# A change to a kernel

A Trainium2 kernel in Tile. Each change is traced through the code before it is run; then its result is given, and at the end why.

## The inputs

From the reference program:

~~~python
kernel_name = 'mk_macaron_d2_jaxref_r8_cc1d8a'
~~~

The reference program's inputs, by name, type and shape:

~~~text
L0_attn_in_features: float32 [8, 512, 128]
L0_attn_W_q: float32 [128, 128]
L0_attn_W_k: float32 [128, 128]
L0_attn_W_v: float32 [128, 128]
L0_attn_W_o: float32 [128, 128]
L0_ffn_router_w: float32 [128, 8]
L0_ffn_router_b: float32 [8]
L0_ffn_W1: float32 [8, 128, 512]
L0_ffn_b1: float32 [8, 512]
L0_ffn_W2: float32 [8, 512, 128]
L0_ffn_b2: float32 [8, 128]
L1_attn_rms_mix_w: float32 [128]
L1_attn_rms_ffn_w: float32 [128]
L1_attn_Wg: float32 [128, 128]
L1_attn_bg: float32 [128]
L1_attn_Wv: float32 [128, 128]
L1_attn_bv: float32 [128]
L1_attn_Wd: float32 [128, 128]
L1_attn_bd: float32 [128]
L1_attn_W_gate: float32 [384, 128]
L1_attn_W_up: float32 [384, 128]
L1_attn_W_out: float32 [128, 384]
L1_ffn_weight: float32 [128, 128]
L1_ffn_bias: float32 [128]
~~~

## The kernel

This version passes the check below.

~~~python
from contextlib import ExitStack
import concourse.bass as bass
import concourse.tile as tile
from concourse import mybir
from concourse.bass import ts
from concourse._compat import with_exitstack
F32 = mybir.dt.float32
BF16 = mybir.dt.bfloat16
I32 = mybir.dt.int32
AF = mybir.ActivationFunctionType
ALU = mybir.AluOpType
AX = mybir.AxisListType
PSUM = bass.MemoryType.PSUM
P = 128
S = 512
NT = S // P
NE = 8
NFC = 4
NH, DK = 16, 8
NR = 4
FB = 32
NGF = 3
C_ID, C_WT, C_MASK, C_ONE, C_ALL = 0, 128, 160, 164, 168
V_MIX, V_FFN, V_BG, V_BV, V_BD, V_BQ = range(6)
@with_exitstack
def kernel_body(
    ctx: ExitStack,
    tc: tile.TileContext,
    x: bass.AP,
    w1: bass.AP,
    b1: bass.AP,
    w2: bass.AP,
    b2: bass.AP,
    rw: bass.AP,
    rb: bass.AP,
    wattn: bass.AP,
    wmix: bass.AP,
    wout: bass.AP,
    vecs: bass.AP,
    wq8: bass.AP,
    consts: bass.AP,
    rope: bass.AP,
    consts_bf: bass.AP,
    sel: bass.AP,
    out: bass.AP,
    stages: int = 6,
):
    nc = tc.nc
    nb = x.shape[1] // S
    scale = 1.0 / float(DK) ** 0.5
    cpool = ctx.enter_context(tc.tile_pool(name="const", bufs=1))
    xpool = ctx.enter_context(tc.tile_pool(name="xs", bufs=1))
    wk = ctx.enter_context(tc.tile_pool(name="wk", bufs=2))
    small = ctx.enter_context(tc.tile_pool(name="small", bufs=4))
    p_big = ctx.enter_context(tc.tile_pool(name="p_big", bufs=2, space=PSUM))
    p_acc = ctx.enter_context(tc.tile_pool(name="p_acc", bufs=2, space=PSUM))
    p_sm = ctx.enter_context(tc.tile_pool(name="p_sm", bufs=2, space=PSUM))
    X = []
    for b in range(nb):
        xt = xpool.tile([P, S], F32, tag=f"x{b}", name=f"x{b}")
        X.append(xt)
    def const(name, ap, dtype=F32):
        t = cpool.tile(list(ap.shape), dtype, tag=name, name=name)
        nc.sync.dma_start(out=t, in_=ap)
        return t
    nc.sync.dma_start(out=X[0], in_=x[:, ts(0, S)])
    cst = const("cst", consts)
    rw_s = const("rw_s", rw)
    rb_s = cpool.tile([P, NE], F32, tag="rb_s", name="rb_s")
    nc.sync.dma_start(out=rb_s, in_=rb.partition_broadcast(P))
    sel_s = const("sel_s", sel)
    b1_s = const("b1_s", b1)
    b2_s = const("b2_s", b2)
    w1_s, w2_s = [], []
    for e in range(NE):
        a = cpool.tile([P, NFC * P], F32, tag=f"w1_{e}", name=f"w1_{e}")
        nc.sync.dma_start(out=a, in_=w1[e])
        w1_s.append(a)
        a = cpool.tile([P, NFC, P], F32, tag=f"w2_{e}", name=f"w2_{e}")
        nc.scalar.dma_start(out=a, in_=w2[e].rearrange("(c p) d -> p c d", p=P))
        w2_s.append(a)
    for b in range(1, nb):
        nc.sync.dma_start(out=X[b], in_=x[:, ts(b, S)])
    rope_s = const("rope_s", rope)
    cbf = const("cbf", consts_bf, BF16)
    wattn_s = const("wattn_s", wattn)
    vec_s = const("vec_s", vecs)
    wq8_s = const("wq8_s", wq8)
    wmix_s = const("wmix_s", wmix)
    wout_s = const("wout_s", wout)
    cos, sin = rope_s[:, 0:S], rope_s[:, S : 2 * S]
    ident = cst[:, C_ID : C_ID + P]
    expert_rank = cst[:, C_WT : C_WT + NT * NE].rearrange("p (t e) -> p t e", e=NE)
    ident_bf, neg_nm, neg_mn = cbf[:, 0:P], cbf[:, P : 2 * P], cbf[:, 2 * P : 3 * P]
    wq_t, wqs_t, wk_t, wks_t, wv_t, wo_t = (wattn_s[:, ts(i, P)] for i in range(6))
    mean_w = cpool.tile([P, P], F32, tag="mean_w", name="mean_w")
    nc.gpsimd.memset(mean_w, 1.0 / P)
    mhalf = cpool.tile([P, NT], F32, tag="mhalf", name="mhalf")
    nc.gpsimd.memset(mhalf, -0.5)
    half_bq = cpool.tile([P, 1], F32, tag="half_bq", name="half_bq")
    nc.vector.tensor_scalar_mul(half_bq, vec_s[:, V_BQ : V_BQ + 1], 0.5)
    nstat = []
    for k in range(2):
        t = cpool.tile([P, NT, NR, P], F32, tag=f"nstat{k}", name=f"nstat{k}")
        nc.gpsimd.memset(t, 0.0)
        nstat.append(t)
    vpad = []
    for k in range(2):
        t = cpool.tile([P, NT * NH, 32], F32, tag=f"vpad{k}", name=f"vpad{k}")
        nc.gpsimd.memset(t, 0.0)
        nc.gpsimd.memset(t[:, :, DK : DK + 1], 1.0)
        vpad.append(t)
    def psum_row(name):
        return p_sm.tile([P, S], F32, tag="sm", name=name)
    def transposed(dst, src):
        nc.tensor.transpose(dst, src, ident)
    def rstd_rows(sq, eps, name):
        ms = psum_row(f"ms_{name}")
        for t in range(NT):
            nc.tensor.matmul(
                ms[:, t : t + 1], sq[:, ts(t, P)], mean_w[:, 0:1], start=True, stop=True
            )
        ve = small.tile([P, NT], F32, tag="ve", name=f"ve_{name}")
        nc.vector.tensor_scalar_add(ve, ms[:, 0:NT], eps)
        rs = small.tile([P, NT], F32, tag="rs", name=f"rs_{name}")
        nc.gpsimd.tensor_tensor(rs, ve, mhalf, ALU.pow)
        rows = psum_row(f"rr_{name}")
        for t in range(NT):
            nc.tensor.matmul(
                rows[:, ts(t, P)], rs[:, t : t + 1].to_broadcast([P, P]), ident,
                start=True, stop=True,
            )
        return rows
    def layernorm(b, name):
        mean = psum_row(f"mean_{name}")
        nc.tensor.matmul(mean, mean_w, X[b], start=True, stop=True)
        xc = wk.tile([P, S], F32, tag="xc", name=f"xc_{name}")
        nc.vector.tensor_tensor(xc, X[b], mean, ALU.subtract)
        sq = wk.tile([P, S], F32, tag="sq", name=f"sq_{name}")
        nc.scalar.activation(sq, xc, AF.Square)
        rows = rstd_rows(sq, 1e-5, name)
        u = wk.tile([P, S], F32, tag="u", name=f"u_{name}")
        nc.vector.tensor_tensor(u, xc, rows, ALU.mult)
        return u
    def bcast(t, n):
        return t.unsqueeze(2).to_broadcast([P, NT, n])
    def first_of_max(l, name):
        m = small.tile([P, NT], F32, tag="rt_m", name=f"m_{name}")
        nc.vector.tensor_reduce(m, l, AX.X, ALU.max)
        k = small.tile([P, NT, NE], F32, tag="rt_k", name=f"k_{name}")
        nc.vector.tensor_tensor(k, l, bcast(m, NE), ALU.is_equal)
        nc.vector.tensor_tensor(k, k, expert_rank, ALU.mult)
        km = small.tile([P, NT], F32, tag="rt_km", name=f"km_{name}")
        nc.vector.tensor_reduce(km, k, AX.X, ALU.max)
        oh = small.tile([P, NT, NE], F32, tag="rt_oh", name=f"oh_{name}")
        nc.vector.tensor_tensor(oh, expert_rank, bcast(km, NE), ALU.is_equal)
        return m, oh
    def moe_pre(b, s):
        name = f"{s}_{b}"
        u = layernorm(b, name)
        lp = psum_row(f"lp_{name}")
        for t in range(NT):
            nc.tensor.matmul(
                lp[:, ts(t, NE)], u[:, ts(t, P)], rw_s, start=True, stop=True
            )
        lg = small.tile([P, NT, NE], F32, tag="rt_l", name=f"lg_{name}")
        nc.vector.tensor_tensor(
            lg, lp[:, 0 : NT * NE].rearrange("p (t e) -> p t e", e=NE),
            rb_s.unsqueeze(1).to_broadcast([P, NT, NE]), ALU.add,
        )
        m1, oh1 = first_of_max(lg, f"a{name}")
        l2 = small.tile([P, NT, NE], F32, tag="rt_l", name=f"l2_{name}")
        nc.vector.scalar_tensor_tensor(l2, oh1, -3.0e38, lg, ALU.mult, ALU.add)
        m2, oh2 = first_of_max(l2, f"b{name}")
        ex = small.tile([P, NT], F32, tag="rt_e", name=f"ex_{name}")
        nc.vector.tensor_tensor(ex, m2, m1, ALU.subtract)
        nc.scalar.activation(ex, ex, AF.Exp)
        g1 = small.tile([P, NT], F32, tag="rt_g1", name=f"g1_{name}")
        nc.vector.tensor_scalar_add(g1, ex, 1.0)
        nc.vector.reciprocal(g1, g1)
        g2 = small.tile([P, NT], F32, tag="rt_g2", name=f"g2_{name}")
        nc.vector.tensor_tensor(g2, ex, g1, ALU.mult)
        nc.vector.tensor_tensor(oh1, oh1, bcast(g1, NE), ALU.mult)
        nc.vector.tensor_tensor(oh2, oh2, bcast(g2, NE), ALU.mult)
        c = small.tile([P, NT, NE], F32, tag="rt_c", name=f"c_{name}")
        nc.vector.tensor_tensor(c, oh1, oh2, ALU.add)
        cp = psum_row(f"cp_{name}")
        for t in range(NT):
            nc.tensor.matmul(
                cp[0:NE, ts(t, P)], c[:, t, :], ident, start=True, stop=True
            )
        ct = wk.tile([NE, S], F32, tag="ct", name=f"ct_{name}")
        nc.scalar.copy(ct, cp[0:NE, :])
        return u, ct
    def moe_main(b, s, state, hook):
        name = f"{s}_{b}"
        u, ct = state
        acc = p_acc.tile([P, S], F32, tag="acc", name=f"acc_{name}")
        nc.tensor.matmul(acc, b2_s, ct, start=True, stop=False)
        pend = None
        def second(e, hs):
            for fc in range(NFC):
                nc.tensor.matmul(
                    acc, w2_s[e][:, fc, :], hs[:, fc, :],
                    start=False, stop=(e == NE - 1 and fc == NFC - 1),
                )
        for e in range(NE):
            cb = psum_row(f"cb_{name}_{e}")
            nc.tensor.matmul(cb, sel_s[:, ts(e, P)], ct, start=True, stop=True)
            hs = wk.tile([P, NFC, S], F32, tag="hs", name=f"hs_{name}_{e}")
            for f2 in range(NFC // 2):
                hp = p_big.tile([P, 2, S], F32, tag="big", name=f"hp_{name}_{e}_{f2}")
                for k in range(2):
                    fc = 2 * f2 + k
                    nc.tensor.matmul(
                        hp[:, k, :], w1_s[e][:, ts(fc, P)], u, start=True, stop=True
                    )
                    hr = wk.tile([P, S], F32, tag="hr", name=f"hr_{name}_{e}_{fc}", bufs=3)
                    i = e * NFC + fc
                    nc.scalar.activation(hr, hp[:, k, :], AF.Relu, bias=b1_s[:, i : i + 1])
                    nc.vector.tensor_tensor(hs[:, fc, :], hr, cb, ALU.mult)
            if pend is not None:
                second(*pend)
            pend = (e, hs)
            if e == 2:
                hook()
        second(*pend)
        nc.vector.scalar_tensor_tensor(X[b], acc, 0.5, X[b], ALU.mult, ALU.add)
    def attn_pre(b, s):
        u = layernorm(b, f"{s}_{b}")
        def roped(w_a, w_b, n):
            pa = p_big.tile([P, 2, S], F32, tag="big", name=f"pp_{n}_{b}")
            nc.tensor.matmul(pa[:, 0, :], w_a, u, start=True, stop=True)
            nc.tensor.matmul(pa[:, 1, :], w_b, u, start=True, stop=True)
            ta = wk.tile([P, S], F32, tag="b0", name=f"ta_{n}_{b}")
            nc.vector.tensor_tensor(ta, pa[:, 0, :], cos, ALU.mult)
            tb = wk.tile([P, S], F32, tag="b1", name=f"tb_{n}_{b}")
            nc.vector.tensor_tensor(tb, pa[:, 1, :], sin, ALU.mult)
            nc.gpsimd.tensor_tensor(ta, ta, tb, ALU.add)
            return ta
        q, k = roped(wq_t, wqs_t, "q"), roped(wk_t, wks_t, "k")
        qm, km = [], []
        for r in range(NR):
            sr = (r + 1) % NR
            t = wk.tile([P, S], F32, tag=f"a{r}", name=f"qm{r}_{b}")
            nc.scalar.activation(t, q, AF.Copy, scale=cst[:, C_MASK + r : C_MASK + r + 1])
            qm.append(t)
            t = wk.tile([P, S], F32, tag=f"a{NR + r}", name=f"km{r}_{b}")
            nc.vector.tensor_scalar(
                t, k, cst[:, C_MASK + r : C_MASK + r + 1], cst[:, C_ONE + sr : C_ONE + sr + 1],
                ALU.mult, ALU.add,
            )
            km.append(t)
        vp = psum_row(f"vp_{b}")
        for t in range(NT):
            nc.tensor.matmul(vp[:, ts(t, P)], u[:, ts(t, P)], wv_t, start=True, stop=True)
        v = vpad[b % 2]
        nc.scalar.copy(v[:, :, 0:DK], vp.rearrange("p (a d) -> p a d", d=DK))
        return qm, km, v
    def attn_main(b, s, state, hook):
        qm, km, v = state
        ns = nstat[b % 2]
        hd = wk.tile([P, NT, P], F32, tag="hd", name=f"hd_{b}")
        hd5 = hd.rearrange("p t (j r d) -> p t j r d", j=4, r=NR)
        def maxima(r):
            c0 = DK * ((r + 1) % NR)
            for i in range(NT):
                n = (i + 1) * P
                for jp in range(2):
                    sc = p_big.tile([P, 2, S], F32, tag="big", name=f"sa_{b}_{r}_{i}_{jp}")
                    for k in range(2):
                        q = slice(32 * (2 * jp + k), 32 * (2 * jp + k) + 32)
                        nc.tensor.matmul(
                            sc[:, k, 0:n], qm[r][q, ts(i, P)], km[r][q, 0:n],
                            start=True, stop=False,
                        )
                    for k in range(2):
                        nc.tensor.matmul(
                            sc[:, k, n - P : n], ident_bf, neg_nm, start=False, stop=True
                        )
                    at = 64 * jp + c0
                    nc.vector.tensor_reduce(
                        ns[:, i, r, at : at + 33 : 32], sc[:, :, 0:n], AX.X, ALU.max,
                        negate=True,
                    )
            st = psum_row(f"st_{b}_{r}")
            for i in range(NT):
                transposed(st[:, ts(i, P)], ns[:, i, r, :])
            qa = wk.tile([P, S], F32, tag="c0", name=f"qa_{b}_{r}")
            nc.vector.tensor_tensor(qa, qm[r], st, ALU.add)
            return qa
        def weigh(r, qa):
            av = p_acc.tile([P, S], F32, tag="acc", name=f"av_{b}_{r}")
            pend = []
            def values(m, jp, pm):
                n = S - m * P
                for k in range(2):
                    j = 2 * jp + k
                    nc.tensor.matmul(
                        av[32 * j : 32 * j + 32, m * P :],
                        v[:, m * NH + NR * j + r, :],
                        pm[:, k, 0:n],
                        start=(m == 0), stop=(m == NT - 1),
                    )
            for jp in range(2):
                for m in range(NT):
                    n = S - m * P
                    sc = p_big.tile([P, 2, S], F32, tag="big", name=f"sb_{b}_{r}_{jp}_{m}")
                    for k in range(2):
                        q = slice(32 * (2 * jp + k), 32 * (2 * jp + k) + 32)
                        nc.tensor.matmul(
                            sc[:, k, 0:n], km[r][q, ts(m, P)], qa[q, m * P :],
                            start=True, stop=False,
                        )
                    for k in range(2):
                        nc.tensor.matmul(
                            sc[:, k, 0:P], ident_bf, neg_mn, start=False, stop=True
                        )
                    pm = wk.tile([P, 2, S], F32, tag="pm", name=f"pm_{b}_{r}_{jp}_{m}", bufs=4)
                    nc.scalar.activation(pm[:, :, 0:n], sc[:, :, 0:n], AF.Exp, scale=scale)
                    pend.append((m, jp, pm))
                    if len(pend) > 1:
                        values(*pend.pop(0))
            values(*pend.pop(0))
            avs = wk.tile([P, S], F32, tag="b0", name=f"avs_{b}_{r}")
            nc.scalar.copy(avs, av)
            avt = psum_row(f"avt_{b}_{r}")
            for t in range(NT):
                transposed(avt[:, ts(t, P)], avs[:, ts(t, P)])
            av4 = avt.rearrange("p (t j d) -> p t j d", t=NT, j=4)
            rd = small.tile([P, NT, 4, 1], F32, tag="rd", name=f"rd_{b}_{r}")
            nc.vector.reciprocal(rd, av4[:, :, :, DK : DK + 1])
            nc.vector.tensor_tensor(
                hd5[:, :, :, r, :], av4[:, :, :, 0:DK],
                rd.to_broadcast([P, NT, 4, DK]), ALU.mult,
            )
        pend = None
        for r in range(NR):
            qa = maxima(r)
            if pend is not None:
                weigh(*pend)
            pend = (r, qa)
            if r == 1:
                hook()
        weigh(*pend)
        hp = psum_row(f"hp_{b}")
        for t in range(NT):
            transposed(hp[:, ts(t, P)], hd[:, t, :])
        ht = wk.tile([P, S], F32, tag="b1", name=f"ht_{b}")
        nc.scalar.copy(ht, hp)
        y = psum_row(f"y_{b}")
        nc.tensor.matmul(y, wo_t, ht, start=True, stop=True)
        nc.vector.tensor_tensor(X[b], X[b], y, ALU.add)
    def quantized(src, g, name):
        am = small.tile([P, 16], F32, tag="q_am", name=f"am_{name}")[:, 0:g]
        nc.vector.tensor_reduce(am, src, AX.X, ALU.max, apply_absolute_value=True)
        sc = small.tile([P, 16], F32, tag="q_sc", name=f"sc_{name}")[:, 0:g]
        nc.vector.tensor_scalar(sc, am, 1.0 / 7.5, 1e-30, ALU.mult, ALU.max)
        rs = small.tile([P, 16], F32, tag="q_rs", name=f"rs_{name}")[:, 0:g]
        nc.vector.reciprocal(rs, sc)
        nsc = small.tile([P, 16], F32, tag="q_ns", name=f"nsc_{name}")[:, 0:g]
        nc.vector.tensor_scalar_mul(nsc, sc, -1.0)
        def work(k, dtype=F32):
            t = wk.tile([P, 16, FB], dtype, tag=f"a{k}", name=f"q{k}_{name}")
            return t[:, 0:g, :]
        def along(t):
            return t.unsqueeze(2).to_broadcast([P, g, FB])
        y = work(0)
        nc.gpsimd.tensor_tensor(y, src, along(rs), ALU.mult)
        iz, iv = work(1, I32), work(2, I32)
        nc.vector.tensor_scalar(
            iz, y.bitcast(I32), 0x7F800000, 0x7F800000, ALU.bitwise_xor, ALU.bitwise_and
        )
        nc.vector.tensor_scalar(iz, iz, 0x40000000, 0x01000000, ALU.min, ALU.add)
        nc.vector.tensor_scalar(iv, iz, -1.0, 0x7F000000, ALU.mult, ALU.add)
        z = work(3)
        nc.vector.tensor_tensor(z, y, iz.bitcast(F32), ALU.mult)
        r, d = work(4), work(5)
        big = 1.5 * 2.0**23
        nc.vector.tensor_scalar(r, z, big, big, ALU.add, ALU.subtract)
        nc.gpsimd.tensor_tensor(d, r, z, ALU.subtract)
        nc.vector.scalar_tensor_tensor(r, d, 0.5, r, ALU.is_ge, ALU.subtract)
        nc.vector.tensor_tensor(z, r, iv.bitcast(F32), ALU.mult)
        nc.gpsimd.tensor_tensor(y, z, along(nsc), ALU.mult)
        return y
    wd = quantized(wq8_s.rearrange("p (g k) -> p g k", k=FB), P // FB, "w")
    wdp = psum_row("wdp")
    transposed(wdp[:, 0:P], wd.rearrange("p g k -> p (g k)"))
    wd_t = cpool.tile([P, P], F32, tag="wd_t", name="wd_t")
    nc.scalar.copy(wd_t, wdp[:, 0:P])
    def fp6_pre(b, s):
        return layernorm(b, f"{s}_{b}")
    def fp6_main(b, s, u, hook):
        name = f"{s}_{b}"
        ut = wk.tile([P, S], F32, tag="b0", name=f"ut_{name}")
        nc.vector.transpose(ut, u)
        hook()
        xd = quantized(ut.rearrange("p (g k) -> p g k", k=FB), S // FB, name)
        xt = wk.tile([P, S], F32, tag="b1", name=f"xdt_{name}")
        nc.vector.transpose(xt, xd.rearrange("p g k -> p (g k)"))
        yp = psum_row(f"yp_{name}")
        nc.tensor.matmul(yp, wd_t, xt, start=True, stop=True)
        yh = wk.tile([P, S], F32, tag="c0", name=f"yh_{name}")
        nc.scalar.activation(yh, yp, AF.Identity, scale=0.5, bias=half_bq)
        nc.gpsimd.tensor_tensor(X[b], X[b], yh, ALU.add)
    def vec(i):
        return vec_s[:, i : i + 1]
    def rmsnorm(u, w, name):
        sq = wk.tile([P, S], F32, tag="sq", name=f"rsq_{name}")
        nc.scalar.activation(sq, u, AF.Square)
        rows = rstd_rows(sq, 1e-6, f"r{name}")
        xn = wk.tile([P, S], F32, tag="b0", name=f"xn_{name}")
        nc.vector.scalar_tensor_tensor(xn, u, w, rows, ALU.mult, ALU.mult)
        return xn
    def mix_pre(b, s):
        u = layernorm(b, f"{s}_{b}")
        return u, rmsnorm(u, vec(V_MIX), f"a{b}")
    def mix_main(b, s, state, hook):
        u, xn = state
        def gate(i, func, bias, n):
            pg = psum_row(f"pg{n}_{b}")
            nc.tensor.matmul(pg, wmix_s[:, ts(i, P)], xn, start=True, stop=True)
            t = wk.tile([P, S], F32, tag=f"a{i}", name=f"gt{n}_{b}")
            nc.scalar.activation(t, pg, func, bias=vec(bias))
            return t
        d = gate(2, AF.Sigmoid, V_BD, "d")
        g = gate(0, AF.Sigmoid, V_BG, "g")
        vv = gate(1, AF.Tanh, V_BV, "v")
        nc.vector.tensor_scalar(d, d, 0.998, 0.001, ALU.mult, ALU.add)
        nc.gpsimd.tensor_tensor(g, g, vv, ALU.mult)
        h = wk.tile([P, S], F32, tag="a3", name=f"scan_{b}")
        nc.vector.tensor_tensor_scan(h, d, g, 0.0, ALU.mult, ALU.add)
        nc.gpsimd.tensor_tensor(u, u, h, ALU.add)
        nc.gpsimd.tensor_tensor(X[b], X[b], u, ALU.add)
        hook()
        xf = rmsnorm(u, vec(V_FFN), f"b{b}")
        yo = p_acc.tile([P, S], F32, tag="acc", name=f"yo_{b}")
        for f in range(NGF):
            pg = p_big.tile([P, 2, S], F32, tag="big", name=f"gu_{b}_{f}")
            nc.tensor.matmul(pg[:, 0, :], wmix_s[:, ts(3 + f, P)], xf, start=True, stop=True)
            nc.tensor.matmul(pg[:, 1, :], wmix_s[:, ts(6 + f, P)], xf, start=True, stop=True)
            sg = wk.tile([P, S], F32, tag="a4", name=f"silu_{b}_{f}")
            nc.scalar.activation(sg, pg[:, 0, :], AF.Silu)
            nc.vector.tensor_tensor(sg, sg, pg[:, 1, :], ALU.mult)
            nc.tensor.matmul(
                yo, wout_s[:, f, :], sg, start=(f == 0), stop=(f == NGF - 1)
            )
        nc.vector.tensor_tensor(X[b], X[b], yo, ALU.add)
    layers = [
        (moe_pre, moe_main), (attn_pre, attn_main), (moe_pre, moe_main),
        (fp6_pre, fp6_main), (mix_pre, mix_main), (fp6_pre, fp6_main),
    ][:stages]
    work = [(s, b) for s in range(len(layers)) for b in range(nb)]
    states = {0: layers[0][0](0, 0)}
    for n, (s, b) in enumerate(work):
        def hook(n=n + 1):
            if n < len(work):
                s2, b2 = work[n]
                states[n] = layers[s2][0](b2, s2)
        layers[s][1](b, s, states.pop(n), hook)
        if s == len(layers) - 1:
            nc.sync.dma_start(out=out[:, ts(b, S)], in_=X[b])
def _constants():
    import ml_dtypes
    import numpy as np
    pos = np.minimum(np.arange(S), 255).astype(np.float32)
    theta = np.float32(10000.0) ** (-2.0 * np.arange(DK // 2, dtype=np.float32) / np.float32(DK))
    ang = pos[None, :] * theta.astype(np.float32)[:, None]
    p = np.arange(P)
    pair = (p % DK) // 2
    c = np.zeros((P, C_ALL), np.float32)
    sign = np.where(p % 2 == 0, -1, 1)[:, None]
    rope = np.concatenate([np.cos(ang)[pair], np.sin(ang)[pair] * sign], axis=1)
    c[:, C_ID : C_ID + P] = np.eye(P)
    c[:, C_WT : C_WT + NT * NE] = np.tile(NE - np.arange(NE), NT)
    for r in range(NR):
        c[:, C_MASK + r] = (p % 32) // DK == r
        c[:, C_ONE + r] = p % 32 == DK * r
    bf = np.zeros((P, 3 * P), np.float32)
    bf[:, 0:P] = np.eye(P)
    bf[:, P : 2 * P] = np.where(p[None, :] > p[:, None], -(2.0**100), 0)
    bf[:, 2 * P :] = np.where(p[:, None] > p[None, :], -(2.0**100), 0)
    sel = np.zeros((NE, NE * P), np.float32)
    for e in range(NE):
        sel[e, e * P : (e + 1) * P] = 1
    return c, rope.astype(np.float32), bf.astype(ml_dtypes.bfloat16), sel
def kernel(**inputs):
    import numpy as np
    import concourse.bacc as bacc
    from concourse.bass_utils import run_bass_kernel_spmd
    a = {k: np.asarray(v) for k, v in inputs.items()}
    x = a["L0_attn_in_features"]
    nb = x.shape[0]
    swap = np.arange(P) ^ 1
    wq, wk, wv, wo = (a[f"L0_attn_W_{n}"] for n in "qkvo")
    c, rope, cbf, sel = _constants()
    vecs = ["L1_attn_rms_mix_w", "L1_attn_rms_ffn_w", "L1_attn_bg", "L1_attn_bv", "L1_attn_bd", "L1_ffn_bias"]
    mix = ["L1_attn_Wg", "L1_attn_Wv", "L1_attn_Wd", "L1_attn_W_gate", "L1_attn_W_up"]
    given = {
        "x": x.reshape(nb * S, P).T,
        "w1": a["L0_ffn_W1"],
        "b1": a["L0_ffn_b1"].reshape(NE * NFC, P).T,
        "w2": a["L0_ffn_W2"],
        "b2": a["L0_ffn_b2"],
        "rw": a["L0_ffn_router_w"],
        "rb": a["L0_ffn_router_b"],
        "wattn": np.concatenate([wq.T, wq[swap].T, wk.T, wk[swap].T, wv.T, wo.T], axis=1),
        "wmix": np.concatenate([a[n].T for n in mix], axis=1),
        "wout": a["L1_attn_W_out"].T.reshape(NGF, P, P).transpose(1, 0, 2),
        "vecs": np.stack([a[n] for n in vecs], axis=1),
        "wq8": a["L1_ffn_weight"],
        "consts": c,
        "rope": rope,
        "consts_bf": cbf,
        "sel": sel,
    }
    nc = bacc.Bacc("TRN2", target_bir_lowering=False, num_devices=1)
    arrays, args = {}, []
    for name, v in given.items():
        v = np.ascontiguousarray(v)
        arrays[f"in_{name}"] = v
        dt = mybir.dt.from_np(v.dtype)
        args.append(nc.dram_tensor(f"in_{name}", v.shape, dt, kind="ExternalInput").ap())
    args.append(nc.dram_tensor("out_x", (P, nb * S), F32, kind="ExternalOutput").ap())
    with tile.TileContext(nc) as tc:
        kernel_body(tc, *args)
    r = run_bass_kernel_spmd(nc, [arrays], core_ids=[0])
    return np.ascontiguousarray(r.results[0]["out_x"].T).reshape(nb, S, P)
~~~

## The check

Each version is built for the chip and then run in the instruction-level simulator with its race detector on. The run must end, and the outputs must be finite and agree with the reference within bounds. A version can fail by a data race, a semaphore race, a deadlock, NaN or inf, wrong values, a read of memory that it has not written, or a refusal by the build. The simulator fills memory that was never written with NaN and refuses most reads of bytes that still belong to an earlier tile. Tile gives a tile its slot at its first write; tiles of one tag take their slots in the order in which the code first writes them, while other ready work may be reordered; a deadlock over slots is found when the kernel is built. The race detector takes semaphore waits and drains, with what follows from them, as order. Queue order serves between TensorE's matmuls and transposes, except in the row-tile case below; on another engine it does not order a compute instruction's write after an earlier compute instruction's read, whatever the distance. It also counts as data races, when nothing orders them, two engines on one PSUM bank and 32-partition quadrant, reads included; two matmuls from different row tiles of one tiling mode into one bank and quadrant; and two Pool instructions in which different Q7 cores both read or both write the same 16 partitions, the cores being counted from each operand's start partition. A wait on an engine's compute instruction covers its earlier compute instructions. Most reads of SBUF or PSUM bytes last written under another tensor's name are refused, padding included.

## Change 1, to the kernel above

~~~diff
--- before.py
+++ after.py
@@ -20,7 +20,7 @@
 NR = 4
 FB = 32
 NGF = 3
-C_ID, C_WT, C_MASK, C_ONE, C_ALL = 0, 128, 160, 164, 168
+C_ID, C_WT, C_MASK, C_HEAD, C_ALL = 0, 128, 160, 164, 196
 V_MIX, V_FFN, V_BG, V_BV, V_BD, V_BQ = range(6)
 @with_exitstack
 def kernel_body(
@@ -239,39 +239,36 @@
             nc.gpsimd.tensor_tensor(ta, ta, tb, ALU.add)
             return ta
         q, k = roped(wq_t, wqs_t, "q"), roped(wk_t, wks_t, "k")
-        qm, km = [], []
-        for r in range(NR):
-            sr = (r + 1) % NR
-            t = wk.tile([P, S], F32, tag=f"a{r}", name=f"qm{r}_{b}")
-            nc.scalar.activation(t, q, AF.Copy, scale=cst[:, C_MASK + r : C_MASK + r + 1])
-            qm.append(t)
-            t = wk.tile([P, S], F32, tag=f"a{NR + r}", name=f"km{r}_{b}")
-            nc.vector.tensor_scalar(
-                t, k, cst[:, C_MASK + r : C_MASK + r + 1], cst[:, C_ONE + sr : C_ONE + sr + 1],
-                ALU.mult, ALU.add,
-            )
-            km.append(t)
         vp = psum_row(f"vp_{b}")
         for t in range(NT):
             nc.tensor.matmul(vp[:, ts(t, P)], u[:, ts(t, P)], wv_t, start=True, stop=True)
         v = vpad[b % 2]
         nc.scalar.copy(v[:, :, 0:DK], vp.rearrange("p (a d) -> p a d", d=DK))
-        return qm, km, v
+        return q, k, v
     def attn_main(b, s, state, hook):
-        qm, km, v = state
+        q, kk, v = state
         ns = nstat[b % 2]
         hd = wk.tile([P, NT, P], F32, tag="hd", name=f"hd_{b}")
         hd5 = hd.rearrange("p t (j r d) -> p t j r d", j=4, r=NR)
         def maxima(r):
             c0 = DK * ((r + 1) % NR)
+            qm = wk.tile([P, S], F32, tag="a4", name=f"qm_{b}_{r}")
+            nc.scalar.activation(qm, q, AF.Copy, scale=cst[:, C_MASK + r : C_MASK + r + 1])
+            km = []
+            for j in range(4):
+                c = C_HEAD + 2 * (NR * j + r)
+                t = wk.tile([P, S], F32, tag=f"a{j}", name=f"km_{b}_{r}_{j}")
+                nc.gpsimd.tensor_scalar(
+                    t, kk, cst[:, c : c + 1], cst[:, c + 1 : c + 2], ALU.mult, ALU.add
+                )
+                km.append(t)
             for i in range(NT):
                 n = (i + 1) * P
                 for jp in range(2):
                     sc = p_big.tile([P, 2, S], F32, tag="big", name=f"sa_{b}_{r}_{i}_{jp}")
                     for k in range(2):
-                        q = slice(32 * (2 * jp + k), 32 * (2 * jp + k) + 32)
                         nc.tensor.matmul(
-                            sc[:, k, 0:n], qm[r][q, ts(i, P)], km[r][q, 0:n],
+                            sc[:, k, 0:n], qm[:, ts(i, P)], km[2 * jp + k][:, 0:n],
                             start=True, stop=False,
                         )
                     for k in range(2):
@@ -287,9 +284,9 @@
             for i in range(NT):
                 transposed(st[:, ts(i, P)], ns[:, i, r, :])
             qa = wk.tile([P, S], F32, tag="c0", name=f"qa_{b}_{r}")
-            nc.vector.tensor_tensor(qa, qm[r], st, ALU.add)
-            return qa
-        def weigh(r, qa):
+            nc.vector.tensor_tensor(qa, qm, st, ALU.add)
+            return km, qa
+        def weigh(r, km, qa):
             av = p_acc.tile([P, S], F32, tag="acc", name=f"av_{b}_{r}")
             pend = []
             def values(m, jp, pm):
@@ -307,9 +304,8 @@
                     n = S - m * P
                     sc = p_big.tile([P, 2, S], F32, tag="big", name=f"sb_{b}_{r}_{jp}_{m}")
                     for k in range(2):
-                        q = slice(32 * (2 * jp + k), 32 * (2 * jp + k) + 32)
                         nc.tensor.matmul(
-                            sc[:, k, 0:n], km[r][q, ts(m, P)], qa[q, m * P :],
+                            sc[:, k, 0:n], km[2 * jp + k][:, ts(m, P)], qa[:, m * P :],
                             start=True, stop=False,
                         )
                     for k in range(2):
@@ -336,10 +332,10 @@
             )
         pend = None
         for r in range(NR):
-            qa = maxima(r)
+            km, qa = maxima(r)
             if pend is not None:
                 weigh(*pend)
-            pend = (r, qa)
+            pend = (r, km, qa)
             if r == 1:
                 hook()
         weigh(*pend)
@@ -475,7 +471,10 @@
     c[:, C_WT : C_WT + NT * NE] = np.tile(NE - np.arange(NE), NT)
     for r in range(NR):
         c[:, C_MASK + r] = (p % 32) // DK == r
-        c[:, C_ONE + r] = p % 32 == DK * r
+        for j in range(4):
+            h = NR * j + r
+            c[:, C_HEAD + 2 * h] = p // DK == h
+            c[:, C_HEAD + 2 * h + 1] = p == 32 * j + DK * ((r + 1) % NR)
     bf = np.zeros((P, 3 * P), np.float32)
     bf[:, 0:P] = np.eye(P)
     bf[:, P : 2 * P] = np.where(p[None, :] > p[:, None], -(2.0**100), 0)
~~~

### Trace

1. The diff, hunk by hunk.
 - Constants: `C_ONE` goes; `C_HEAD = 164` and `C_ALL = 196` come in, so `cst` widens from 168 to 196 columns.
 - `attn_pre`: the loop building four `qm` (tags `a0`–`a3`) and four `km` (`a4`–`a7`) is removed, and it now returns `q, k, v`.
 - `maxima`: builds `qm` (tag `a4`, ScalarE) and four `km` (tags `a0`–`a3`, Pool) per `r`. The score matmuls take all 128 partitions instead of a 32-partition slice.
 - `qa` and return: `qa` is formed from the new `qm`; `km, qa` are returned.
 - `weigh`: takes `km`; its scores also span 128 partitions.
 - Driver loop: `pend` carries `km`.
 - `_constants`: per head, a mask column and a one-hot column.

2. Constants. The head index is h = 4j + r, from 0 to 15, and the columns are 164 + 2h and 165 + 2h. The last column is 195, inside 196. `const("cst", consts)` takes its shape from the array. `C_ONE` had two uses, one in `attn_pre` and one in `_constants`, and both are removed. This closes.

3. Values. For j = 0, r = 0, `km` holds k on partitions 0–7, a 1 on partition 8 and 0 elsewhere. `qm` is masked to heads of class r = 0, so its partition 8 is 0 and the score is head 0's dot product. For `qa`, `st` carries the negated maxima at partitions 64·jp + 32k + c0, which is 32j + 8 for r = 0. For each j only its own row meets a 1. For r = 3, c0 = 0 and the one-hot is at 32j, which matches. The unused columns of `nstat` were cleared by memset. The arithmetic is sound.

4. Operand legality. `nc.gpsimd.tensor_scalar` reads `kk` and two `[P, 1]` columns of `cst`, all SBUF and fp32; no PSUM operand reaches Pool. The 128-partition matmuls use one row tile where four were used before. `neg_nm` still accumulates on the same columns with `start=False`. No fault here.

5. Lifetimes of `q` and `k`. `roped` returns `ta = wk.tile([P, S], F32, tag="b0", ...)`. Pool `wk` has `bufs=2`, so `q` and `k` together fill both `b0` slots. Formerly their last readers were in the removed loop of `attn_pre`. Now `q` is read by the `qm` activation and `kk` by the `km` instructions in every `maxima(r)`, up to r = 3. Who else first-writes `b0` in that span? `avs = wk.tile([P, S], F32, tag="b0", ...)` in each `weigh(r)`.

6. First trip, block 0. Call order is maxima(0), maxima(1), weigh(0), hook, maxima(2), weigh(1), maxima(3), weigh(2), weigh(3). Does `avs_0_0` already lock up? It needs the slot of `q`, whose readers include qm for r = 2 and 3. Tag `a4` has two slots. qm for r = 2 needs qm of r = 0 released, after its `qa` add; qm for r = 3 needs qm of r = 1 released, after `qa` of r = 1. Neither needs weigh(0), so both ScalarE activations are ready work that can be brought forward. `q` can thus be freed and `avs_0_0` can get its slot. This one is escapable through reordering.

7. The hook at r = 1. In block 0 with nb at least 2, the next work item is (attention, block 1), so `hook()` runs `attn_pre(1)`. That first-writes `ta_q_1` and `ta_k_1`, both tag `b0`, before `avs_0_1`. The `b0` order is q_0, k_0, avs_0_0, q_1, k_1, avs_0_1, avs_0_2, avs_0_3.
 - q_1 can take the slot of `avs_0_0` once the transposes of weigh(0) have read it.
 - k_1 needs k_0 released, hence the km of r = 3. That needs the `a0`–`a3` slots of r = 1, released after weigh(1)'s score matmuls. Those precede `avs_0_1` and may run, so k_1 may be written.

8. Then `avs_0_1`. Both `b0` slots hold q_1 and k_1. What releases either? Their last readers are in attn_main(1): the qm for r = 3 for q_1, the km for r = 3 for k_1. Can those be brought forward past `avs_0_1`?
 - For qm of block 1, r = 3, the `a4` slot of qm r = 1 must be released by its `qa` add, which reads `st_1_1`.
 - `st` is a `psum_row`, tag `sm`. In code order `avt_0_1` of weigh(1) is first written before `st_0_3`, and so before `st_1_0` and `st_1_1`.
 - `avt_0_1` is written by `transposed(avt[:, ts(t, P)], avs[:, ts(t, P)])`, which reads `avs_0_1`.

 So `avs_0_1` waits for q_1 or k_1, q_1's release waits for `st_1_1`, that waits in tag order for `avt_0_1`, and that waits for `avs_0_1`. For k_1 the km of block 1, r = 3 waits for weigh(1) of block 1, which reads `qa` made from `st_1_1`: the same ring.

9. Is nb at least 2? `nb = x.shape[1] // S` with x given as `(nb * S, P)` transposed. `vpad[b % 2]`, `nstat[b % 2]` and `for b in range(1, nb)` are written for several blocks. With nb = 1 the hook would call `moe_pre`, which writes no `b0` tile, and the ring would not form.

10. Remaining places. `km` per r has two slots per tag: r = 2 reuses r = 0's after weigh(0), which precedes maxima(2), so that closes. `qa` in `c0` behaves as before. Space shrinks by tags `a5`–`a7` in attention, though `quantized` still uses `a5`.

11. Weighing. Values and operands hold. The two-slot `b0` tag now keeps q and k of the next block alive across `avs` writes of the present one, and the ring of step 8 uses only first-write order within tags, so reordering other work does not open it. It depends on nb being at least 2, which the double buffers suggest strongly. The forecast is a slot deadlock found when the kernel is built.

Verdict before the run: it deadlocks (chance of passing: 5 in 100).

### Result

The version deadlocked.

~~~text
DeadlockException: Deadlock detected!
Tile qm_1_1_3119 (needed by I-3120, InstActivation from kernel.py::256) is waiting for a slot of tag 'a4' of pool 'wk' (bufs=2); all of that tag's slots are held by qm_0_3_2812, qm_1_0_3054.
Tile avs_0_1_2802 (needed by I-2803, InstTensorCopy from kernel.py::322) is waiting for a slot of tag 'b0' of pool 'wk' (bufs=2); all of that tag's slots are held by ta_k_1_2653, ta_q_1_2645.
Tile km_1_1_0_3121 (needed by I-3122, InstTensorScalarPtr from kernel.py::261) is waiting for a slot of tag 'a0' of pool 'wk' (bufs=2); all of that tag's slots are held by km_0_3_0_2814, km_1_0_0_3056.
Tile km_1_1_1_3123 (needed by I-3124, InstTensorScalarPtr from kernel.py::261) is waiting for a slot of tag 'a1' of pool 'wk' (bufs=2); all of that tag's slots are held by km_0_3_1_2816, km_1_0_1_3058.
Tile km_1_1_2_3125 (needed by I-3126, InstTensorScalarPtr from kernel.py::261) is waiting for a slot of tag 'a2' of pool 'wk' (bufs=2); all of that tag's slots are held by km_0_3_2_2818, km_1_0_2_3060.
Tile km_1_1_3_3127 (needed by I-3128, InstTensorScalarPtr from kernel.py::261) is waiting for a slot of tag 'a3' of pool 'wk' (bufs=2); all of that tag's slots are held by km_0_3_3_2820, km_1_0_3_3062.
If the tiles on a line above must be live at the same time, raise bufs= for their tag or give some of them another tag.
  line 524, in kernel: with tile.TileContext(nc) as tc:
~~~

## Trying a fix

Step 8 found this ring: `avs_0_1` waits for `b0`, held by `ta_q_1` and `ta_k_1`; `qm_1_1` shows the `a4` wait. Rotated q and k need their own slots, two per name, because the hook writes block 1's while block 0's are still read.

~~~diff
--- before.py
+++ after.py
@@ -233,5 +233,5 @@
             nc.tensor.matmul(pa[:, 0, :], w_a, u, start=True, stop=True)
             nc.tensor.matmul(pa[:, 1, :], w_b, u, start=True, stop=True)
-            ta = wk.tile([P, S], F32, tag="b0", name=f"ta_{n}_{b}")
+            ta = wk.tile([P, S], F32, tag=f"rot_{n}", name=f"ta_{n}_{b}")
             nc.vector.tensor_tensor(ta, pa[:, 0, :], cos, ALU.mult)
             tb = wk.tile([P, S], F32, tag="b1", name=f"tb_{n}_{b}")
~~~

Tags `rot_q` and `rot_k` each hold two blocks, and a third block's tile follows the last reader of the first. `avs` then never waits for them, and in code order `a4`, `km` and `c0` slots are released before reuse. The new tags take 8 KiB per partition, as the dropped `a6` and `a7` did; `cst` grows by only 112 bytes. A hidden fault in the new Pool instructions is the remaining risk, and a small one. Chance of passing: 92 in 100.

The patched version passed the check.

The pass confirms the cause: with `ta` under `rot_q` and `rot_k`, the build orders every instruction, and no second fault showed. The patched version was not run on a chip. It cures the fault, adds no order, and keeps the per-head `km` and 128-partition matmuls whole. It gives up the space that dropping `a6` and `a7` had freed. Two slots per name are what `bufs=2` gives; that one would not do is not shown. Giving `avs` a tag of its own is another place, untried.

## Why change 1 failed

The deciding rule, stated with the check, is that tiles of one tag are first written in code order, so ready work cannot overtake inside a tag.

In the first kernel `ta` and `avs` shared a tag too, but the loop in `attn_pre` copied `q` and `k` into masked tiles with tags `a0` to `a7`, which, in code order, released both before any score of that block was taken.

On a chip. The build stops while the instructions are being ordered, so no program exists and nothing reaches a chip.

The trace in hindsight. The forecast was right, by the right cause; steps 7 and 8 decided it. Step 11 says the ring "uses only first-write order within tags". It also needs full slots and data reads: the `qm` activations read `q`, the `qa` add reads `qm` and `st`, and the transposes into `avt_0_1` read `avs_0_1`.

Step 8 followed block 1's r = 3 tiles through `st_1_1`. That chain is valid, but the message shows the stall earlier, at `qm_1_1`, behind `qm_0_3` and so, by the code, `st_0_3`, which the step mentioned only in passing. Step 9 inferred several blocks; `ta_q_1` in the message settles it.

To carry over. When a change moves a tile's last reader later, as here from a prefetch stage into the main stage, list the tiles of its tag first written in between, and check that each of them finds a slot whose release does not depend on it.
